# A change to a kernel

A Trainium2 kernel in Tile for eight cores. Each change is traced through the code before it is run; then its result is given, and at the end why.

## The inputs

From the reference program:

~~~python
kernel_name = 'mk_seq_postln_d1_jaxref_r8_c03fac'
~~~

The reference program's inputs, by name, type and shape, before any split over the cores:

~~~text
L0_attn_x: bfloat16 [1, 2048, 128]
L0_attn_Wq: bfloat16 [128, 128]
L0_attn_Wk: bfloat16 [128, 128]
L0_attn_Wv: bfloat16 [128, 256]
L0_attn_Wg: bfloat16 [128, 256]
L0_attn_Wgk1: bfloat16 [128, 16]
L0_attn_Wgk2: bfloat16 [16, 128]
L0_attn_bgk2: bfloat16 [128]
L0_attn_Wo: bfloat16 [256, 128]
L0_attn_g_norm_weight: bfloat16 [64]
L0_ffn_Wr: bfloat16 [128, 8]
L0_ffn_br: bfloat16 [8]
L0_ffn_W1: bfloat16 [8, 128, 512]
L0_ffn_b1: bfloat16 [8, 512]
L0_ffn_W2: bfloat16 [8, 512, 128]
L0_ffn_b2: bfloat16 [8, 128]
~~~

## The kernel

This version passes the check below.

~~~python
from contextlib import ExitStack
import concourse.bass as bass
from concourse import mybir
from concourse.masks import make_identity
ACT = mybir.ActivationFunctionType
OP = mybir.AluOpType
BF = mybir.dt.bfloat16
F32 = mybir.dt.float32
U16 = mybir.dt.uint16
ET = mybir.EngineType
def input_shard_spec():
    return {"L0_attn_x": (None, ("core_a", "core_b", "hbm"), None)}
def kernel(tc, ins, outs):
    nc = tc.nc
    PE, DV, SC, GP, SY = nc.tensor, nc.vector, nc.scalar, nc.gpsimd, nc.sync
    x, out = ins["L0_attn_x"], outs[0]
    def sync_dep(frm, to, why):
        tc.add_manual_dep(frm.ins, to.ins.name, mybir.DependencyInfo(mybir.DependencyClass.Sync, mybir.DependencyReason.DATA), reason=why)
    with tc.sbuf_pool(name="sb", bufs=1) as sb, tc.sbuf_pool(name="wk", bufs=4) as wk, tc.psum_pool(name="psd", bufs=1) as psd, tc.psum_pool(name="ps", bufs=7) as psp:
        def T(shape, dt, name):
            return sb.tile(shape, dt, name=name)
        def PS(shape, dt=F32, name="p"):
            return psp.tile(shape, dt, name=name, tag="ps")
        SC.preload_act_table_set("natural_log_exp_and_others")
        xn = T([128, 2, 128], BF, "xn")
        SY.dma_start(out=xn[:], in_=x[0].rearrange("(p t) d -> p t d", t=2))
        wg1 = T([128, 16], BF, "wg1")
        SC.dma_start(out=wg1[:], in_=ins["L0_attn_Wgk1"][:, :])
        wg2 = T([17, 128], BF, "wg2")
        SY.dma_start(out=wg2[0:16, :], in_=ins["L0_attn_Wgk2"][:, :])
        SC.dma_start(out=wg2[16:17, :], in_=ins["L0_attn_bgk2"][:].unsqueeze(0))
        wkv = T([128, 384], BF, "wkv")
        SY.dma_start(out=wkv[:, 0:128], in_=ins["L0_attn_Wk"][:, :])
        SY.dma_start(out=wkv[:, 128:384], in_=ins["L0_attn_Wv"][:, :])
        wq = T([128, 128], BF, "wq")
        SY.dma_start(out=wq[:], in_=ins["L0_attn_Wq"][:, :])
        wg = T([128, 256], BF, "wg")
        SY.dma_start(out=wg[:], in_=ins["L0_attn_Wg"][:, :])
        wo = T([128, 2, 128], BF, "wo")
        SY.dma_start(out=wo[:], in_=ins["L0_attn_Wo"].rearrange("(j p) d -> p j d", p=128))
        w1 = T([128, 8, 512], BF, "w1")
        w2 = T([128, 8, 4, 128], BF, "w2")
        w1d = ins["L0_ffn_W1"].rearrange("e d h -> d e h")
        w2d = ins["L0_ffn_W2"].rearrange("e (p c) d -> p e c d", c=4)
        SY.dma_start(out=w1[:, 0:4], in_=w1d[:, 0:4])
        gw = T([128, 1], BF, "gw")
        for j in range(2):
            SY.dma_start(out=gw[64 * j:64 * j + 64, :], in_=ins["L0_attn_g_norm_weight"][:].unsqueeze(1))
        wr = T([128, 8], BF, "wr")
        SY.dma_start(out=wr[:], in_=ins["L0_ffn_Wr"][:, :])
        br = T([128, 8], BF, "br")
        SY.dma_start(out=br[:], in_=ins["L0_ffn_br"][:].unsqueeze(0).broadcast_to([128, 8]))
        b1 = T([128, 8, 4], BF, "b1")
        SY.dma_start(out=b1[:], in_=ins["L0_ffn_b1"].rearrange("e (p c) -> p e c", c=4))
        b2 = T([8, 128], BF, "b2")
        SY.dma_start(out=b2[:], in_=ins["L0_ffn_b2"][:, :])
        late = [SY.dma_start(out=w2[:, 0:4], in_=w2d[:, 0:4]),
                SY.dma_start(out=w2[:, 4:8], in_=w2d[:, 4:8]),
                SY.dma_start(out=w1[:, 4:8], in_=w1d[:, 4:8])]
        idb = T([128, 128], BF, "idb")
        U = T([128, 128], BF, "U")
        Cx = T([128, 144], BF, "Cx")
        woT = T([128, 2, 128], BF, "woT")
        xtp = T([128, 2, 128], BF, "xtp")
        nlst, lst = T([128, 128], BF, "nlst"), T([128, 128], BF, "lst")
        nones, ones = T([128, 128], BF, "nones"), T([128, 128], BF, "ones")
        r1 = T([17, 256], BF, "r1")
        hm = T([128, 4, 64], BF, "hm")
        cm = T([128, 8, 4, 16], BF, "cm")
        at = [T([128, 8, 4, 16], BF, f"at{t}") for t in range(2)]
        one1 = T([1, 128], F32, "one1")
        big = T([1, 16], F32, "big")
        lt8, st8 = T([8, 8], F32, "lt8"), T([8, 8], F32, "st8")
        bo = T([128, 128], BF, "bo")
        io8 = T([128, 8], F32, "io8")
        wos = T([128, 2, 144], BF, "wos")
        MA = T([128, 512], BF, "MA")
        MB = T([128, 4, 128], BF, "MB")
        MAk = MA[:, 0:256].rearrange("p (i j) -> p i j", i=4)
        zd = T([128, 512], BF, "zd")
        pdum = psd.tile([128, 512], F32, name="pdum")
        msgt = T([1, 128], F32, "msgt")
        msg = T([128, 64], BF, "msg")
        evt = T([8, 128], F32, "evt")
        every = T([128, 8, 64], BF, "every")
        def tril(m, op, val, pat, base=0, mul=1):
            GP.memset(m[:], val)
            GP.affine_select(out=m[:], in_=m[:], pattern=pat, compare_op=op, fill=0.0, base=base, channel_multiplier=mul)
        def warm(*ns):
            for n in ns:
                PE.matmul(pdum[:, 0:n], lhsT=zd[:, 0:128], rhs=zd[:, 0:n], start=True, stop=True)
        def exp16(o, i):
            SC.activation(o, i, ACT.Exp, scale=-1.0 / 16)
        def mb_cols(i):
            n = 16 * (i + 5)
            DV.tensor_tensor(MB[:, i, 0:n], U[:, 16 * i + 71:16 * i + 72].broadcast_to([128, n]), U[:, 0:n], OP.subtract)
        with tc.manual_schedule(engines={ET.PE, ET.Activation, ET.DVE, ET.Pool}):
            make_identity(nc, idb[:])
            tril(U, OP.is_ge, 1.0, [[1, 128]], mul=-1)
            GP.memset(r1[:], 1.0)
            exchange = ExitStack()
            cc = exchange.enter_context(tc.collective(replica_groups=[list(range(8))], shared_outs=[evt[:], every[:]], sems=2))
            tril(nlst, OP.is_gt, -1.0, [[-1, 128]])
            GP.memset(nones[:], -1.0)
            GP.memset(big[:, 0:8], 0.0)
            GP.memset(big[:, 8:16], 1.0e6)
            tril(lt8, OP.is_gt, 1.0, [[-1, 8]])
            tril(st8, OP.is_gt, 1.0, [[1, 8]], mul=-1)
            tril(lst, OP.is_gt, 1.0, [[-1, 128]])
            GP.memset(ones[:], 1.0)
            GP.memset(one1[:], 1.0)
            GP.memset(hm[:], 0.0)
            for h in range(4):
                GP.memset(hm[32 * h:32 * h + 32, h, :], 1.0)
            tril(cm, OP.is_ge, 1.0, [[16, 8], [0, 4], [1, 16]], mul=-1)
            GP.memset(bo[:], 0.0)
            GP.memset(bo[0:64, 0:64], 1.0 / 64)
            GP.memset(bo[64:128, 64:128], 1.0 / 64)
            GP.tensor_scalar(Cx[:, 0:128], idb[:], -1.0 / 128, None, OP.add)
            GP.iota(io8[:], pattern=[[1, 8]], base=0, channel_multiplier=0, allow_small_or_imprecise_dtypes=True)
            pid = SC.partition_id()
            tri = T([8, 8], F32, "tri")
            bigr = T([1, 8], F32, "bigr")
            DV.memset(zd[:], 0.0)
            DV.memset(MA[:, 0:256], 0.0)
            DV.memset(MB[:], 0.0)
            for t in range(2):
                DV.memset(at[t][:], 0.0)
            for i in range(3):
                mb_cols(i)
            warm(512, 512, 512, 256)
            px = [PS([128, 128], BF, name=f"px{t}") for t in range(2)]
            for t in range(2):
                PE.transpose(px[t][:], xn[:, t, :], idb[:])
            warm(128, 128, 128, 64)
            xt = T([128, 128, 2], BF, "xt")
            xtf = xt[:].rearrange("d p t -> d (p t)")
            DV.tensor_copy(xt[:, :, 0], px[0][:])
            SC.copy(xt[:, :, 1], px[1][:])
            pr = [PS([16, 128], name=f"pr{b}") for b in range(2)]
            for b in range(2):
                PE.matmul(pr[b][:], lhsT=wg1[:], rhs=xtf[:, 128 * b:128 * b + 128], start=True, stop=True)
            warm(128, 128, 128, 64)
            mb_cols(3)
            DV.tensor_copy(MA[:, 384:512], U[:])
            DV.tensor_copy(r1[0:16, 0:128], pr[0][:])
            SC.copy(r1[0:16, 128:256], pr[1][:])
            pz = PS([128, 2, 128], name="pz")
            for b in range(2):
                PE.matmul(pz[:, b, :], lhsT=r1[:, 128 * b:128 * b + 128], rhs=wg2[:], start=True, stop=True)
            for i in range(4):
                n = 16 * (i + 1)
                DV.tensor_tensor(MAk[:, i, 0:n], U[:, 16 * i + 7:16 * i + 8].broadcast_to([128, n]), U[:, 0:n], OP.subtract)
            DV.tensor_tensor(MA[:, 256:384].rearrange("p (i j) -> p i j", i=8), U[:].rearrange("p (i j) -> p i j", i=8),
                             U[:, 7::16].unsqueeze(2).broadcast_to([128, 8, 16]), OP.subtract)
            za = T([128, 2, 128], F32, "za")
            zab = T([128, 2, 128], BF, "zab")
            zm = T([128, 2, 128], BF, "zm")
            SC.activation(tri[:], lt8[:], ACT.Copy, scale=st8[:, bass.ds(pid, 1)])
            SC.copy(bigr[:], big[:, bass.ds(8 - pid, 8)])
            SC.activation(za[:], pz[:], ACT.Abs)
            SC.activation(za[:], za[:], ACT.Exp, scale=-1.0)
            SC.activation(zab[:], za[:], ACT.Ln, bias=1.0)
            DV.tensor_scalar(zm[:], pz[:], -160.0, 0.0, OP.max, OP.min)
            pkv = [PS([128, 384], name=f"pkv{b}") for b in range(2)]
            kv = T([128, 2, 384], BF, "kv")
            for b in range(2):
                PE.matmul(pkv[b][:], lhsT=xtf[:, 128 * b:128 * b + 128], rhs=wkv[:], start=True, stop=True)
            DV.tensor_copy(kv[:, 0, :], pkv[0][:])
            prv = PS([128, 2, 128], name="prv")
            prv2 = PS([128, 128], name="prv2")
            def sums(src, l, o, last):
                kw = dict(start=False, stop=last, skip_group_check=True)
                PE.matmul(prv[:, 0, :], lhsT=l[:], rhs=src[:, 0, :], **kw)
                PE.matmul(prv[:, 1, :], lhsT=l[:], rhs=src[:, 1, :], **kw)
                PE.matmul(prv[:, 0, :], lhsT=o[:], rhs=src[:, 1, :], **kw)
            PE.matmul(prv[:].rearrange("p a b -> p (a b)"), lhsT=zd[:, 0:128], rhs=zd[:, 0:256], start=True, stop=True)
            pk = PS([128, 256], name="pk")
            PE.matmul(pk[:], lhsT=wkv[:, 0:128], rhs=xtf, start=True, stop=True)
            sums(zm, nlst, nones, False)
            PE.matmul(prv2[:], lhsT=nlst[:], rhs=zm[:, 0, :], start=True, stop=False)
            pq = PS([128, 256], name="pq")
            PE.matmul(pq[:], lhsT=wq[:], rhs=xtf, start=True, stop=True)
            sums(zab, lst, ones, True)
            PE.matmul(prv2[:], lhsT=lst[:], rhs=zab[:, 0, :], start=False, stop=True)
            sp = T([128, 2, 128], BF, "sp")
            DV.tensor_tensor(sp[:], zab[:], zm[:], OP.subtract)
            SC.copy(kv[:, 1, :], pkv[1][:])
            erv = T([128, 3, 128], BF, "erv")
            exp16(erv[:, 0:2, :], prv[:])
            kr = T([128, 3, 128], BF, "kr")
            kt = T([128, 256], BF, "kt")
            qs = T([128, 256], BF, "qs")
            SCL = 32.0 ** -0.5
            DV.tensor_copy(kt[:, 0:128], pk[:, 0:128])
            DV.tensor_scalar(qs[:, 0:128], pq[:, 0:128], SCL, None, OP.mult)
            def mm_M(t, part):
                p = PS([128, 512], name=f"pM{t}{part}")
                PE.matmul(p[:], lhsT=sp[:, t, :], rhs=(MB[:].rearrange("p a b -> p (a b)") if part else MA[:]), start=True, stop=True)
                return p
            pM00 = mm_M(0, 0)
            ptot = PS([1, 128], name="ptot")
            for b in range(2):
                PE.matmul(ptot[:], lhsT=ones[:, 0:1], rhs=sp[:, b, :], start=(b == 0), stop=(b == 1))
            DV.tensor_tensor(kr[:, 0:2, :], erv[:, 0:2, :], kv[:, :, 0:128], OP.mult)
            DV.tensor_copy(msgt[:], ptot[:])
            DV.tensor_copy(kt[:, 128:256], pk[:, 128:256])
            pM01 = mm_M(0, 1)
            pS = PS([128, 64], name="pS")
            for b in range(2):
                for h in range(4):
                    PE.matmul(pS[32 * h:32 * h + 32, :], lhsT=kr[:, b, 32 * h:32 * h + 32], rhs=kv[:, b, 128 + 64 * h:192 + 64 * h],
                              start=(b == 0), stop=(b == 1), tile_position=(0, 32 * h))
            DV.tensor_copy(msg[:], pS[:])
            DV.tensor_scalar(qs[:, 128:256], pq[:, 128:256], SCL, None, OP.mult)
            s0, s1 = cc.sems
            inc0 = cc.remote_dma_broadcast_einops(evt[:], msgt[:], remote_sem=s0, repeat="R p f -> S (R p) f")
            inc1 = cc.remote_dma_broadcast_einops(every[:], msg[:], remote_sem=s1, repeat="R p f -> S p R f")
            cc.wait_inc(s0, inc0, acquire=[evt[:]])
            cc.wait_inc(s1, inc1, acquire=[every[:]])
            exchange.close()
            eA = [T([128, 512], BF, f"eA{t}") for t in range(2)]
            eB = [T([128, 4, 128], BF, f"eB{t}") for t in range(2)]
            qh = [T([128, 8, 16], BF, f"qh{t}") for t in range(2)]
            qbd = [T([128, 8, 4, 16], BF, f"qbd{t}") for t in range(2)]
            khe = [T([128, 4, 64], BF, f"khe{t}") for t in range(2)]
            kho = [T([128, 4, 128], BF, f"kho{t}") for t in range(2)]
            stb = T([128, 4, 64], BF, "stb")
            qi = T([128, 128], BF, "qi")
            qc = T([128, 256], BF, "qc")
            po = [PS([128, 2, 128], name=f"po{t}") for t in range(2)]
            def ex(t, p0, p1):
                exp16(eA[t][:], p0[:])
                exp16(eB[t][:].rearrange("p a b -> p (a b)"), p1[:])
            def q_hat(t):
                DV.tensor_tensor(qh[t][:].rearrange("p a b -> p (a b)"), qs[:, 128 * t:128 * t + 128], eA[t][:, 256:384], OP.mult)
            def q_bd(t, eng):
                eng.tensor_tensor(qbd[t][:], qh[t][:].unsqueeze(2).broadcast_to([128, 8, 4, 16]), hm[:, :, 0:16].unsqueeze(1).broadcast_to([128, 8, 4, 16]), OP.mult)
            def k_hat(t):
                DV.tensor_tensor(khe[t][:], eA[t][:, 0:256].rearrange("p (i j) -> p i j", i=4), kt[:, 128 * t:128 * t + 64].unsqueeze(1).broadcast_to([128, 4, 64]), OP.mult)
                DV.tensor_tensor(kho[t][:], eB[t][:], kt[:, 128 * t:128 * t + 128].unsqueeze(1).broadcast_to([128, 4, 128]), OP.mult)
            def scores(t):
                p = PS([128, 8, 4, 16], name=f"pat{t}")
                PE.matmul(p[64:128, 0:4].rearrange("p a b c -> p (a b c)"), lhsT=zd[:, 0:64], rhs=zd[:, 0:256], start=True, stop=True)
                for i in range(4):
                    PE.matmul(p[0:64, i], lhsT=khe[t][:, i, :], rhs=qbd[t][:, i], start=True, stop=True)
                for i in range(4):
                    PE.matmul(p[:, 4 + i], lhsT=kho[t][:, i, :], rhs=qbd[t][:, 4 + i], start=True, stop=True)
                return p
            def select(t, pat):
                DV.copy_predicated(at[t][:], cm[:].bitcast(U16), pat[:])
            def half(t, b):
                return po[t][:].rearrange("p j (i B I b) -> p j i B I b", i=4, B=2, b=2)[:, :, :, b]
            def perm(ap):
                return ap.rearrange("p (a i b t) -> p t i a b", i=4, b=2, t=2)
            def intra(b):
                for t in range(2):
                    for h in range(4):
                        h0 = 64 * (h % 2)
                        PE.matmul(half(t, b)[h0:h0 + 64, h // 2], lhsT=kv[:, b, 128 + 64 * h:192 + 64 * h],
                                  rhs=at[b][:, :, h, :].rearrange("p I (i b t) -> p t i I b", i=4, b=2)[:, t], start=False, stop=False, skip_group_check=True)
            ex(0, pM00, pM01)
            exp16(erv[:, 2, :], prv2[:])
            pM10 = mm_M(1, 0)
            pM11 = mm_M(1, 1)
            ex(1, pM10, pM11)
            pg = PS([128, 2, 2, 128], name="pg")
            for j in range(2):
                for t in range(2):
                    PE.matmul(pg[:, t, j, :], lhsT=wg[:, 128 * j:128 * j + 128], rhs=perm(xtf)[:, t], start=True, stop=True)
            pg = pg[:].rearrange("p t j n -> p t (j n)")
            for t in range(2):
                PE.matmul(po[t][:].rearrange("p a b -> p (a b)"), lhsT=zd[:, 0:128], rhs=zd[:, 0:256], start=True, stop=True)
            q_hat(0)
            k_hat(0)
            q_bd(0, DV)
            GP.tensor_tensor(kr[:, 2, :], erv[:, 2, :], kv[:, 0, 0:128], OP.mult)
            warm(256, 256)
            q_hat(1)
            q_bd(1, DV)
            k_hat(1)
            pw = PS([128, 8], name="pw")
            PE.matmul(pw[:], lhsT=one1[:], rhs=bigr[:], start=True, stop=False)
            PE.matmul(pw[:], lhsT=evt[:], rhs=tri[:], start=False, stop=True)
            GP.tensor_tensor(qi[:], qs[:, 128:256], eA[1][:, 384:512], OP.mult)
            GP.tensor_tensor(qc[:, 0:128], qs[:, 0:128], eA[0][:, 384:512], OP.mult)
            pats0 = scores(0)
            pwo = PS([128, 264], name="pwo")
            for j in range(2):
                PE.matmul(pwo[:, 128 * j:128 * j + 128], lhsT=wo[:, j, :], rhs=idb[:], start=True, stop=True)
            PE.matmul(pwo[:, 256:264], lhsT=Cx[:, 0:128], rhs=wr[:], start=True, stop=True)
            pP = PS([128, 64], name="pP")
            for h in range(4):
                PE.matmul(pP[32 * h:32 * h + 32, :], lhsT=kr[:, 2, 32 * h:32 * h + 32], rhs=kv[:, 0, 128 + 64 * h:192 + 64 * h],
                          start=True, stop=True, tile_position=(0, 32 * h))
            pats1 = scores(1)
            got = PE.matmul(pdum[0:64, 0:64], lhsT=every[:, 7, :], rhs=every[:, 0, :], start=True, stop=True)
            ws = T([128, 8], F32, "ws")
            NDG = 6
            dg = T([128, NDG, 128], BF, "dg")
            wev = T([128, 8 - NDG, 64], BF, "wev")
            sP = T([128, 64], BF, "sP")
            sg = T([128, 2, 256], F32, "sg")
            sgb = T([128, 2, 256], BF, "sgb")
            gt = T([128, 2, 256], BF, "gt")
            SC.activation(sg[:], pg, ACT.Relu, bias=40.0)
            exp16(ws[:], pw[:])
            SC.activation(sg[:], sg[:], ACT.Exp, scale=-1.0, bias=40.0)
            SC.copy(sP[:], pP[:])
            for s in range(NDG, 8):
                SC.activation(wev[:, s - NDG, :], every[:, s, :], ACT.Copy, scale=ws[:, s:s + 1])
            SC.activation(sg[:], sg[:], ACT.Ln, bias=1.0)
            SC.activation(sgb[:], sg[:], ACT.Exp, scale=-1.0)
            GP.affine_select(out=dg[:], in_=ws[:, 0:NDG].unsqueeze(2).broadcast_to([128, NDG, 128]), pattern=[[0, NDG], [-1, 128]], compare_op=OP.is_equal, fill=0.0, base=0, channel_multiplier=1)
            GP.tensor_tensor(stb[:], sP[:].unsqueeze(1).broadcast_to([128, 4, 64]), hm[:], OP.mult)
            GP.tensor_tensor(qc[:, 128:256], qi[:], eA[0][:, 511:512].broadcast_to([128, 128]), OP.mult)
            select(0, pats0)
            warm(256)
            psi = PS([128, 64], name="psi")
            for s in range(8):
                if s < NDG:
                    PE.matmul(psi[:], lhsT=dg[:, s, :], rhs=every[:, s, :], start=(s == 0), stop=False)
                else:
                    PE.matmul(psi[:], lhsT=idb[:], rhs=wev[:, s - NDG, :], start=False, stop=(s == 7))
            intra(0)
            sin = T([128, 4, 64], BF, "sin")
            select(1, pats1)
            DV.tensor_tensor(sin[:], psi[:].unsqueeze(1).broadcast_to([128, 4, 64]), hm[:], OP.mult)
            for t in range(2):
                for j in range(2):
                    PE.matmul(half(t, 1)[:, j], lhsT=stb[:, 2 * j:2 * j + 2, :].rearrange("p a b -> p (a b)"), rhs=perm(qi[:])[:, t], start=False, stop=False, skip_group_check=True)
            intra(1)
            DV.tensor_copy(woT[:].rearrange("p j k -> p (j k)"), pwo[:, 0:256])
            DV.tensor_copy(Cx[:, 128:136], pwo[:, 256:264])
            DV.tensor_tensor(Cx[:, 136:144], pwo[:, 256:264], Cx[:, 128:136], OP.subtract)
            for t in range(2):
                for j in range(2):
                    PE.matmul(po[t][:, j, :], lhsT=sin[:, 2 * j:2 * j + 2, :].rearrange("p a b -> p (a b)"), rhs=perm(qc[:])[:, t], start=False, stop=True, skip_group_check=True)
            pwc = PS([128, 2, 136], name="pwc")
            for j in range(2):
                PE.matmul(pwc[:, j, :], lhsT=woT[:, j, :], rhs=Cx[:, 0:136], start=True, stop=True)
                PE.matmul(pwc[:, j, 128:136], lhsT=woT[:, j, :], rhs=Cx[:, 136:144], start=False, stop=True, skip_group_check=True)
            DV.tensor_tensor(gt[:], sgb[:], pg, OP.mult)
            DV.tensor_scalar(wos[:, :, 0:136], pwc[:], gw[:], None, OP.mult)
            GP.tensor_copy(xtp[:].rearrange("d t (i a b) -> d t i a b", i=4, b=2), xt[:].rearrange("d (a i b) t -> d t i a b", i=4, b=2))
            for d in late:
                sync_dep(d, got, "weights behind the state exchange")
            WIDE = ((0, 1), (1, 1), (3, 1), (4, 1), (5, 1), (7, 1))
            nb1 = T([128, 8, 4], F32, "nb1")
            b1z = T([128, 2 * len(WIDE), 8], BF, "b1z")
            GP.tensor_scalar(nb1[:], b1[:], -1.0, None, OP.mult)
            GP.memset(b1z[:], 0.0)
            for k, (e, c2) in enumerate(WIDE):
                GP.tensor_copy(b1z[:, 2 * k:2 * k + 2, e], b1[:, e, 2 * c2:2 * c2 + 2])
            gtt = gt[:].rearrange("p t (j n) -> p t j n", j=2)
            sq = [T([128, 2, 128], BF, f"sq{t}") for t in range(2)]
            og = [T([128, 2, 128], BF, f"og{t}") for t in range(2)]
            of = [T([128, 2, 128], BF, f"of{t}") for t in range(2)]
            rs = [T([128, 2, 128], BF, f"rs{t}") for t in range(2)]
            pms = [PS([128, 256], name=f"pms{t}") for t in range(2)]
            pa = [PS([128, 144], name=f"pa{t}") for t in range(2)]
            px1 = [PS([128, 128], BF, name=f"px1{t}") for t in range(2)]
            x1 = T([128, 2, 128], F32, "x1")
            x1n = T([128, 2, 128], BF, "x1n")
            x1b = T([128, 2, 128], BF, "x1b")
            sqj = T([128, 2, 128], BF, "sqj")
            ss = T([128, 2], F32, "ss")
            rr = T([128, 2], F32, "rr")
            scr = T([128, 2, 8], F32, "scr")
            mx = T([128, 2, 8], F32, "mx")
            ix = T([128, 2, 8], mybir.dt.uint32, "ix")
            ww = T([128, 2], F32, "ww")
            ed = T([128, 2], F32, "ed")
            we = T([128, 2, 8], F32, "we")
            wt2 = T([128, 2, 8], F32, "wt2")
            web = T([128, 2, 8], BF, "web")
            wtb = T([8, 2, 128], BF, "wtb")
            acc = T([128, 2, 128], F32, "acc")
            bb = T([128, 2, 128], F32, "bb")
            cen = T([128, 2, 128], F32, "cen")
            b2c = T([8, 128], BF, "b2c")
            fin = T([128, 256], BF, "fin")
            st62 = T([128, 2, 6], F32, "st62")
            mv2 = T([128, 2, 2], F32, "mv2")
            rr2 = T([128, 2], F32, "rr2")
            hb, py, ph, ty = [None] * 8, [None] * 8, {}, {}
            psc = pdum[:, 0:16].rearrange("p (t e) -> p t e", t=2)
            pwt = pdum[0:8, 0:256].rearrange("p (t n) -> p t n", t=2)
            pbc = pdum[0:8, 256:384]
            pbb = pdum[:, 256:512].rearrange("p (t d) -> p t d", t=2)
            def w1p(e, c2):
                if hb[e] is None:
                    hb[e] = wk.tile([128, 4, 256], BF, name="hb")
                p = ph[e, c2] = PS([128, 2, 256], name="ph")
                for k2 in range(2):
                    PE.matmul(p[:, k2, :], lhsT=w1[:, e, 2 * c2 + k2::4], rhs=x1bf, start=True, stop=True)
            def ev_act(e, c2, ks=(0, 1)):
                for k2 in ks:
                    c = 2 * c2 + k2
                    SC.activation(hb[e][:, c, :], ph[e, c2][:, k2, :], ACT.Relu, bias=b1[:, e, c:c + 1])
            def ev_dve(e, c2):
                assert (e, c2) in WIDE
                c = slice(2 * c2, 2 * c2 + 2)
                DV.tensor_tensor(hb[e][:, c, :], ph[e, c2][:], nb1[:, e, c].unsqueeze(2).broadcast_to([128, 2, 256]), OP.max)
            def ffn2(e):
                if e < 4:
                    if e % 2 == 0:
                        py[e] = PS([128, 2, 2, 128], name="py")
                        py[e], py[e + 1] = py[e][:, 0], py[e][:, 1]
                else:
                    py[e] = PS([128, 2, 128], name="py")[:]
                for t in range(2):
                    for c in range(4):
                        PE.matmul(py[e][:, t, :], lhsT=hb[e][:, c, 128 * t:128 * t + 128], rhs=w2[:, e, c, :], start=(c == 0), stop=(c == 3))
            def scale(e):
                y = ty[e] = wk.tile([128, 2, 128], F32, name="ty")
                DV.tensor_tensor(y[:], py[e], we[:, :, e:e + 1].broadcast_to([128, 2, 128]), OP.mult)
            def comb(e, first=None):
                if e not in ty:
                    scale(e)
                GP.tensor_tensor(acc[:], (first if first is not None else acc)[:], ty[e][:], OP.add)
            def comb_dve(e):
                for t in range(2):
                    DV.scalar_tensor_tensor(acc2[:, t, :], py[e][:, t, :], we[:, t, e:e + 1], acc2[:, t, :], OP.mult, OP.add)
            def score(t, part):
                c = 128 + 8 * part
                DV.scalar_tensor_tensor(scr[:, t, :], pa[t][:, c:c + 8], rr[:, t:t + 1], scr[:, t, :] if part else br[:], OP.mult, OP.add)
            def top2():
                for t in range(2):
                    DV.max(mx[:, t, :], scr[:, t, :])
                DV.tensor_tensor(ed[:], mx[:, :, 1], mx[:, :, 0], OP.subtract)
            def top2_index():
                for t in range(2):
                    DV.max_index(ix[:, t, :], mx[:, t, :], scr[:, t, :])
                for k, w_ in ((0, we), (1, wt2)):
                    DV.tensor_tensor(w_[:], io8[:].unsqueeze(1).broadcast_to([128, 2, 8]), ix[:, :, k:k + 1].broadcast_to([128, 2, 8]), OP.is_equal)
            def weights():
                DV.tensor_scalar(ww[:], ed[:], 1.0, None, OP.add)
                DV.tensor_tensor(wt2[:], wt2[:], ed[:].unsqueeze(2).broadcast_to([128, 2, 8]), OP.mult)
                DV.reciprocal(ww[:], ww[:])
                DV.tensor_tensor(we[:], we[:], wt2[:], OP.add)
                DV.tensor_tensor(we[:], we[:], ww[:].unsqueeze(2).broadcast_to([128, 2, 8]), OP.mult)
                GP.tensor_copy(web[:], we[:])
            def bias_const():
                PE.matmul(pbc, lhsT=idb[0:8, 0:8], rhs=b2[:], start=True, stop=False)
                for k in range(len(WIDE)):
                    e, c2 = WIDE[k]
                    for k2 in range(2):
                        PE.matmul(pbc, lhsT=b1z[:, 2 * k + k2, :], rhs=w2[:, e, 2 * c2 + k2, :], start=False, stop=(k == len(WIDE) - 1 and k2 == 1))
            def bias2():
                for t in range(2):
                    PE.matmul(pwt[:, t, :], lhsT=web[:, t, :], rhs=idb[:], start=True, stop=True)
                SC.copy(wtb[:], pwt)
            def bias2_mm():
                for t in range(2):
                    PE.matmul(pbb[:, t, :], lhsT=wtb[:, t, :], rhs=b2c[:], start=True, stop=True)
            def bias2_add():
                DV.tensor_tensor(bb[:], x1[:], pbb, OP.add)
            SC.activation(sq[0][:], po[0][:], ACT.Square)
            SC.activation(sq[1][:], po[1][:], ACT.Square)
            DV.tensor_tensor(og[0][:], gtt[:, 0], po[0][:], OP.mult)
            DV.tensor_tensor(og[1][:], gtt[:, 1], po[1][:], OP.mult)
            for t in range(2):
                PE.matmul(pms[t][:], lhsT=bo[:], rhs=sq[t][:].rearrange("p a b -> p (a b)"), start=True, stop=True)
            for t in range(2):
                PE.matmul(pa[t][:], lhsT=xtp[:, t, :], rhs=Cx[:], start=True, stop=False)
            warm(512, 512)
            DV.scalar_tensor_tensor(wos[:, :, 136:144], pwc[:, :, 128:136], gw[:], wos[:, :, 128:136], OP.mult, OP.subtract)
            for t in range(2):
                SC.activation(pms[t][:], pms[t][:], ACT.Ln, bias=1e-5)
            for t in range(2):
                SC.activation(rs[t][:].rearrange("p a b -> p (a b)"), pms[t][:], ACT.Exp, scale=-0.5)
                DV.tensor_tensor(of[t][:], og[t][:], rs[t][:], OP.mult)
                for j in range(2):
                    PE.matmul(pa[t][:], lhsT=of[t][:, j, :], rhs=wos[:, j, :], start=False, stop=(j == 1))
                if t == 0:
                    warm(256)
            warm(512)
            bias_const()
            for t in range(2):
                SC.activation(sqj[:, t, :], pa[t][:, 0:128], ACT.Square, accum_out=ss[:, t:t + 1])
            SC.activation(rr[:], ss[:], ACT.Ln, scale=1.0 / 128, bias=1e-5)
            SC.activation(rr[:], rr[:], ACT.Exp, scale=-0.5)
            DV.tensor_scalar(x1n[:, 0, :], pa[0][:, 0:128], rr[:, 0:1], None, OP.mult)
            SC.activation(x1n[:, 1, :], pa[1][:, 0:128], ACT.Copy, scale=rr[:, 1:2])
            for t in range(2):
                PE.transpose(px1[t][:], x1n[:, t, :], idb[:])
            score(0, 0)
            score(1, 0)
            score(0, 1)
            DV.tensor_copy(x1b[:, 0, :], px1[0][:])
            SC.copy(b2c[:], pbc)
            SC.copy(x1b[:, 1, :], px1[1][:])
            x1bf = x1b[:].rearrange("p a b -> p (a b)")
            score(1, 1)
            top2()
            for t in range(2):
                SC.activation(x1[:, t, :], pa[t][:, 0:128], ACT.Copy, scale=rr[:, t:t + 1])
            w1p(0, 0)
            ev_act(0, 0)
            w1p(0, 1)
            ev_dve(0, 1)
            SC.activation(ed[:], ed[:], ACT.Exp)
            w1p(1, 0)
            ev_act(1, 0)
            w1p(1, 1)
            top2_index()
            ev_dve(1, 1)
            w1p(2, 0)
            ev_act(2, 0)
            weights()
            w1p(2, 1)
            ev_act(2, 1)
            ffn2(0)
            w1p(3, 1)
            ev_dve(3, 1)
            w1p(3, 0)
            ev_act(3, 0)
            ffn2(1)
            w1p(4, 1)
            ev_dve(4, 1)
            bias2()
            w1p(4, 0)
            ev_act(4, 0)
            scale(0)
            scale(1)
            GP.tensor_tensor(acc[:], ty[0][:], ty[1][:], OP.add)
            ffn2(2)
            w1p(5, 0)
            ev_act(5, 0)
            bias2_mm()
            bias2_add()
            GP.tensor_tensor(acc[:], acc[:], bb[:], OP.add)
            ffn2(3)
            comb(2)
            comb(3)
            w1p(5, 1)
            ev_dve(5, 1)
            w1p(6, 0)
            ev_act(6, 0)
            ffn2(4)
            scale(4)
            acc2 = ty[4]
            w1p(7, 1)
            ev_dve(7, 1)
            w1p(6, 1)
            ev_act(6, 1)
            ffn2(5)
            w1p(7, 0)
            ev_act(7, 0)
            comb_dve(5)
            for t in range(2):
                DV.tensor_tensor(acc[:, t, :], acc2[:, t, :], acc[:, t, :], OP.add)
            acc2 = acc
            ffn2(6)
            comb_dve(6)
            py7 = [PS([128, 128], name=f"py7{t}") for t in range(2)]
            for t in range(2):
                for c in (2, 3, 0, 1):
                    PE.matmul(py7[t][:], lhsT=hb[7][:, c, 128 * t:128 * t + 128], rhs=w2[:, 7, c, :], start=(c == 2), stop=(c == 1))
                DV.scalar_tensor_tensor(acc[:, t, :], py7[t][:], we[:, t, 7:8], acc[:, t, :], OP.mult, OP.add)
            for t in range(2):
                DV.bn_stats(st62[:, t, :], acc[:, t, :])
            for t in range(2):
                DV.bn_aggr(mv2[:, t, :], st62[:, t, :])
            SC.activation(rr2[:], mv2[:, :, 1], ACT.Ln, bias=1e-5)
            SC.activation(rr2[:], rr2[:], ACT.Exp, scale=-0.5)
            for t in range(2):
                DV.tensor_scalar(cen[:, t, :], acc[:, t, :], mv2[:, t, 0:1], None, OP.subtract)
            DV.tensor_scalar(fin[:, 0:128], cen[:, 0, :], rr2[:, 0:1], None, OP.mult)
            SC.activation(fin[:, 128:256], cen[:, 1, :], ACT.Copy, scale=rr2[:, 1:2])
        ev = [T([128, 512], BF, f"ev{i}") for i in range(4)]
        od = out[0].rearrange("(q i b) d -> i q (b d)", i=4, b=4)
        with tc.collective(replica_groups=[list(range(8))], shared_outs=[e[:] for e in ev], sems=4) as cc:
            for i in range(4):
                inc = cc.remote_dma_broadcast_einops(ev[i][:], fin[32 * i:32 * i + 32, :], remote_sem=cc.sems[i], repeat="R (a b) f -> S (R a) (b f)", sizes={"b": 2})
                cc.wait_inc(cc.sems[i], inc, acquire=[ev[i][:]])
        for i in range(4):
            SY.dma_start(out=od[i], in_=ev[i][:])
~~~

## The check

Each version is built for the chip and then run in the instruction-level simulator with its race detector on. The run must end, and the outputs must be finite and agree with the reference within bounds. A version can fail by a data race, a semaphore race, a deadlock, NaN or inf, wrong values, a read of memory that it has not written, or a refusal by the build. The simulator fills memory that was never written with NaN and refuses most reads of bytes that still belong to an earlier tile. Tile gives a tile its slot at its first write; tiles of one tag take their slots in the order in which the code first writes them, while other ready work may be reordered; a deadlock over slots is found when the kernel is built. The race detector takes semaphore waits and drains, with what follows from them, as order. Queue order serves between TensorE's matmuls and transposes, except in the row-tile case below; on another engine it does not order a compute instruction's write after an earlier compute instruction's read, whatever the distance. It also counts as data races, when nothing orders them, two engines on one PSUM bank and 32-partition quadrant, reads included; two matmuls from different row tiles of one tiling mode into one bank and quadrant; and two Pool instructions in which different Q7 cores both read or both write the same 16 partitions, the cores being counted from each operand's start partition. A wait on an engine's compute instruction covers its earlier compute instructions. Most reads of SBUF or PSUM bytes last written under another tensor's name are refused, padding included.

## Change 1, to the kernel above

~~~diff
--- before.py
+++ after.py
@@ -279,9 +279,9 @@
             q_hat(1)
             q_bd(1, DV)
             k_hat(1)
-            pw = PS([128, 8], name="pw")
-            PE.matmul(pw[:], lhsT=one1[:], rhs=bigr[:], start=True, stop=False)
-            PE.matmul(pw[:], lhsT=evt[:], rhs=tri[:], start=False, stop=True)
+            pw = PS([128, 16], name="pw")
+            PE.matmul(pw[:, 0:8], lhsT=one1[:], rhs=bigr[:], start=True, stop=False)
+            PE.matmul(pw[:, 0:8], lhsT=evt[:], rhs=tri[:], start=False, stop=True)
             GP.tensor_tensor(qi[:], qs[:, 128:256], eA[1][:, 384:512], OP.mult)
             GP.tensor_tensor(qc[:, 0:128], qs[:, 0:128], eA[0][:, 384:512], OP.mult)
             pats0 = scores(0)
@@ -304,7 +304,7 @@
             sgb = T([128, 2, 256], BF, "sgb")
             gt = T([128, 2, 256], BF, "gt")
             SC.activation(sg[:], pg, ACT.Relu, bias=40.0)
-            exp16(ws[:], pw[:])
+            exp16(ws[:], pw[:, 0:8])
             SC.activation(sg[:], sg[:], ACT.Exp, scale=-1.0, bias=40.0)
             SC.copy(sP[:], pP[:])
             for s in range(NDG, 8):
@@ -332,22 +332,24 @@
             intra(1)
             DV.tensor_copy(woT[:].rearrange("p j k -> p (j k)"), pwo[:, 0:256])
             DV.tensor_copy(Cx[:, 128:136], pwo[:, 256:264])
+            DV.tensor_tensor(gt[:, 0], sgb[:, 0], pg[:, 0], OP.mult)
             DV.tensor_tensor(Cx[:, 136:144], pwo[:, 256:264], Cx[:, 128:136], OP.subtract)
             for t in range(2):
                 for j in range(2):
                     PE.matmul(po[t][:, j, :], lhsT=sin[:, 2 * j:2 * j + 2, :].rearrange("p a b -> p (a b)"), rhs=perm(qc[:])[:, t], start=False, stop=True, skip_group_check=True)
-            pwc = PS([128, 2, 136], name="pwc")
+            wom = T([128, 2], F32, "wom")
             for j in range(2):
-                PE.matmul(pwc[:, j, :], lhsT=woT[:, j, :], rhs=Cx[:, 0:136], start=True, stop=True)
-                PE.matmul(pwc[:, j, 128:136], lhsT=woT[:, j, :], rhs=Cx[:, 136:144], start=False, stop=True, skip_group_check=True)
-            DV.tensor_tensor(gt[:], sgb[:], pg, OP.mult)
-            DV.tensor_scalar(wos[:, :, 0:136], pwc[:], gw[:], None, OP.mult)
+                PE.matmul(pw[:, 8 + j:9 + j], lhsT=woT[:, j, :], rhs=ones[:, 0:1], start=True, stop=True)
+            DV.tensor_scalar(wom[:], pw[:, 8:10], 1.0 / 128, None, OP.mult)
+            DV.tensor_tensor(gt[:, 1], sgb[:, 1], pg[:, 1], OP.mult)
             GP.tensor_copy(xtp[:].rearrange("d t (i a b) -> d t i a b", i=4, b=2), xt[:].rearrange("d (a i b) t -> d t i a b", i=4, b=2))
             for d in late:
                 sync_dep(d, got, "weights behind the state exchange")
             WIDE = ((0, 1), (1, 1), (3, 1), (4, 1), (5, 1), (7, 1))
             nb1 = T([128, 8, 4], F32, "nb1")
             b1z = T([128, 2 * len(WIDE), 8], BF, "b1z")
+            gwf = T([128, 1], F32, "gwf")
+            GP.tensor_copy(gwf[:], gw[:])
             GP.tensor_scalar(nb1[:], b1[:], -1.0, None, OP.mult)
             GP.memset(b1z[:], 0.0)
             for k, (e, c2) in enumerate(WIDE):
@@ -357,6 +359,7 @@
             og = [T([128, 2, 128], BF, f"og{t}") for t in range(2)]
             of = [T([128, 2, 128], BF, f"of{t}") for t in range(2)]
             rs = [T([128, 2, 128], BF, f"rs{t}") for t in range(2)]
+            pwc = PS([128, 2, 8], name="pwc")
             pms = [PS([128, 256], name=f"pms{t}") for t in range(2)]
             pa = [PS([128, 144], name=f"pa{t}") for t in range(2)]
             px1 = [PS([128, 128], BF, name=f"px1{t}") for t in range(2)]
@@ -458,14 +461,21 @@
                 DV.tensor_tensor(bb[:], x1[:], pbb, OP.add)
             SC.activation(sq[0][:], po[0][:], ACT.Square)
             SC.activation(sq[1][:], po[1][:], ACT.Square)
+            for t in range(2):
+                PE.matmul(pms[t][:], lhsT=bo[:], rhs=sq[t][:].rearrange("p a b -> p (a b)"), start=True, stop=True)
+                if t == 0:
+                    for j in range(2):
+                        for part in range(2):
+                            PE.matmul(pwc[:, j, :], lhsT=woT[:, j, :], rhs=Cx[:, 128 + 8 * part:136 + 8 * part], start=(part == 0), stop=(part == 1))
             DV.tensor_tensor(og[0][:], gtt[:, 0], po[0][:], OP.mult)
+            for j in range(2):
+                DV.tensor_scalar(wos[:, j, 0:128], wo[:, j, :], wom[:, j:j + 1], gwf[:], OP.subtract, OP.mult)
+            DV.tensor_scalar(wos[:, :, 128:136], pwc[:], gw[:], None, OP.mult)
             DV.tensor_tensor(og[1][:], gtt[:, 1], po[1][:], OP.mult)
-            for t in range(2):
-                PE.matmul(pms[t][:], lhsT=bo[:], rhs=sq[t][:].rearrange("p a b -> p (a b)"), start=True, stop=True)
             for t in range(2):
                 PE.matmul(pa[t][:], lhsT=xtp[:, t, :], rhs=Cx[:], start=True, stop=False)
             warm(512, 512)
-            DV.scalar_tensor_tensor(wos[:, :, 136:144], pwc[:, :, 128:136], gw[:], wos[:, :, 128:136], OP.mult, OP.subtract)
+            DV.scalar_tensor_tensor(wos[:, :, 136:144], pwc[:], gw[:], wos[:, :, 128:136], OP.mult, OP.subtract)
             for t in range(2):
                 SC.activation(pms[t][:], pms[t][:], ACT.Ln, bias=1e-5)
             for t in range(2):
~~~

### Trace

1. Hunks in order.
   - (a) `pw` grows from [128,8] to [128,16] in pool tag `ps` (7 slots, one bank each). The two old matmuls go to columns 0:8.
   - (b) `exp16` reads `pw[:, 0:8]`.
   - (c) `gt` is split in two halves. The 136-wide `pwc` and its matmuls leave. `wom` [128,2] F32 appears, from two one-column matmuls into `pw[:, 8:10]`. `wos[:, :, 0:136]` is no longer written there.
   - (d) `gwf`, F32, is copied from `gw` on Pool.
   - (e) `pwc` becomes [128,2,8].
   - (f) The `pms` matmuls move ahead of `og`, with four `pwc` matmuls between `pms[0]` and `pms[1]`. `wos` is filled on VectorE in two column ranges.
   - (g) The last `wos` slice reads `pwc[:]`.

2. Does the longer life of `pw` starve the seven `ps` slots? First writes from `pM10` on run `pM10, pM11, pg, po0, po1, pw, pat0, pwo, pP, pat1, psi`. At `pat0` the live set is the first seven. `pwo` and `pP` take the slots of `pM10` and `pM11`, which `ex(1, pM10, pM11)` releases. Then `pg, po0, po1, pw, pat0, pwo, pP` are live: seven. Before the change `pw` could be released by `exp16` in time for `pat1`; now it is held to `wom`.
   - So `pat1` waits for either `SC.copy(sP[:], pP[:])` or `select(0, pats0)`.
   - ScalarE before the `sP` copy needs `pg` and `pw`, and both are produced on the PE queue ahead of `scores(1)`. VectorE before `select(0)` has `q_hat`, `q_bd`, `k_hat` and the `pats0` matmuls as its needs, all earlier.
   - Neither path needs `pat1`, so the PE stalls for a time and goes on.

3. The next taker is `psi`. With `pat1` placed, one of `pat0` and `pP` is left over, and it is released by an instruction that needs nothing from `psi`: `select(0)` stands ahead of the `sin` operation on VectorE, and the `sP` copy stands ahead of `wev` on ScalarE. Live afterwards: `pg, po0, po1, pw, pat1, pwo, psi`, seven again.

4. Late takers: `pms0, pwc, pms1, pa0, pa1`. Only `po0` and `po1` must still be alive, so five slots have to come free. The releases are `select(1)` for `pat1`, the `sin` operation for `psi`, the `Cx[:, 136:144]` subtraction for `pwo`, `wom` for `pw`, and `gt[:, 1]` for `pg`. All five stand on VectorE before `og[0]` and before the new `wos` operations that need `pwc`.
   - `wom` needs the `pw[:, 8 + j:9 + j]` matmuls. Those stand on the PE after the closing `po` matmuls, and need `woT` and `sin`, both earlier on VectorE.
   - `px1` then takes slots that `og`, or later readers of `pms`, release; the PE operations that those readers need come before it. No cycle appears.

5. Is VectorE's wait for `pwc` circular? `DV.tensor_scalar(wos[:, :, 128:136], pwc[:], ...)` waits for PE matmuls that read `woT` and `Cx[:, 128:144]`, both written earlier on VectorE, and that follow `pms[0]`, which needs `sq[0]`. `sq[0]` is ScalarE work on finished `po[0]`. `og` is not needed by any of them. The order closes.

6. The accumulation bits of `pw`. Columns 0:8 finish with `stop=True`, and `exp16` reads them. Column 8 is then written with `start=True, stop=True`, and column 9 likewise. The Trainium skill's PSUM page says that such a first matmul clears bits over the whole 2 KiB bank and its written quadrants, not data. Column 8 gets no later addition, so its value stands while column 9 clears its bit. Columns 10:16 are never read.

7. Can the PE write `pw[:, 8:9]` while ScalarE reads `pw[:, 0:8]`? Both lie in one bank and all quadrants. The reader writes `ws`, which feeds `dg` and `wev`, hence `psi`, hence `sin`, hence the `po` matmuls that precede the new writes on the PE. The read is complete by then through data alone, and Tile also tracks the bank within the tensor.

8. `pwc` bits: j=0 part 0 starts, part 1 adds; j=1 part 0 clears the bank, by which time the j=0 pair is complete; part 1 adds on columns 8:16. No group stays open across a clear. `pms[0]` is another tile in another bank, with its own group closed.

9. Values. `pwo[:, 128j:...]` is the transpose of `wo[:, j, :]`, so `woT` has partition d and column k. The product of `lhsT=woT[:, j, :]` with `ones[:, 0:1]` gives, in partition k, the sum over d of `wo[k, j, d]`; 1/128 makes it the row mean. The old columns 0:128 were `wo` times (identity − 1/128), which is `wo` minus that mean. The new `(wo - wom) * gwf` is the same, row by row.

10. Router columns: `pwc` now accumulates `woT` with `Cx[:, 128:136]` and with `Cx[:, 136:144]`. That is the same sum that old columns 128:136 held. `wos[:, :, 128:136]` and the residue in 136:144 follow unchanged. All 144 columns of `wos` have a writer before the `of` matmuls: 0:128 for j = 0 and 1, then 128:136, then 136:144. `Cx` is still complete for `pa`.

11. Operand legality. `tensor_scalar` takes two pointer scalars, `wom[:, j:j + 1]` and `gwf[:]`; the skill's Vector page requires one dtype for both, and both are F32. Input, scalars and output all start at partition 0 in SBUF. The [128,2,8] operations have a single PSUM input. `gt[:, 0]`, `sgb[:, 0]` and `pg[:, 0]` are each [128,256], since `pg` was rebound to `p t (j n)`. The one-column matmul has K=128, M=128, N=1 with bf16 operands and F32 output.

12. `gwf` writer: `GP.tensor_copy(gwf[:], gw[:])` comes after two DMAs that fill partitions 0:64 and 64:128 of `gw`. Its Pool predecessors need only `xt`, `qi`, `sP` and `ws`, so VectorE's wait for it ends. Both operands start at partition 0, so each core keeps its own sixteen partitions. `wo` is DMA-filled and not rewritten.

13. VectorE and ScalarE on shared banks: `pg` is read by the `Relu` and then by the two `gt` halves, ordered by `sg`, `sgb`. `po` reads by `sq` and `og` are a same-bank pair of one tensor, which Tile orders. The moved `pms` matmuls touch neither.

14. Weighing: no access without a writer, no slot cycle, equal algebra and legal scalars. The riskiest new access is the late write to `pw[:, 8:10]`, with the tile held through `pat1`; `SC.copy(sP[:], pP[:])` frees the slot, and the `ws`–`psi`–`sin` chain orders the bank. The forecast is a pass, with a small remainder for slot placement.

Verdict before the run: it passes the check (chance of passing: 88 in 100).

### Result

The version passed the check.

## Why change 1 passed

A near version read memory that it had not written, or went out of bounds:

~~~text
concourse.bass_interp.WorkerFailure: Worker process crashed during simulation: 1 (exit code 1), 2 (exit code 1), 3 (exit code 1), 4 (exit code 1), 5 (exit code 1), 6 (exit code 1), 7 (exit code 1), 8 (exit code 1)
Worker 1 raised RuntimeError: Attempt to read data for psum tensor pwc_483 (id: 28) accessed memory that's potentially conflicting with
- psi_417 (line 23, id: 27)
(The other workers' errors are in this exception's `raised`, and on stderr.)
~~~

From that version to this one:

~~~diff
--- before.py
+++ after.py
@@ -462,4 +462,10 @@
             SC.activation(sq[0][:], po[0][:], ACT.Square)
             SC.activation(sq[1][:], po[1][:], ACT.Square)
+            for t in range(2):
+                PE.matmul(pms[t][:], lhsT=bo[:], rhs=sq[t][:].rearrange("p a b -> p (a b)"), start=True, stop=True)
+                if t == 0:
+                    for j in range(2):
+                        for part in range(2):
+                            PE.matmul(pwc[:, j, :], lhsT=woT[:, j, :], rhs=Cx[:, 128 + 8 * part:136 + 8 * part], start=(part == 0), stop=(part == 1))
             DV.tensor_tensor(og[0][:], gtt[:, 0], po[0][:], OP.mult)
             for j in range(2):
@@ -467,10 +473,4 @@
             DV.tensor_scalar(wos[:, :, 128:136], pwc[:], gw[:], None, OP.mult)
             DV.tensor_tensor(og[1][:], gtt[:, 1], po[1][:], OP.mult)
-            for t in range(2):
-                PE.matmul(pms[t][:], lhsT=bo[:], rhs=sq[t][:].rearrange("p a b -> p (a b)"), start=True, stop=True)
-                if t == 0:
-                    for j in range(2):
-                        for part in range(2):
-                            PE.matmul(pwc[:, j, :], lhsT=woT[:, j, :], rhs=Cx[:, 128 + 8 * part:136 + 8 * part], start=(part == 0), stop=(part == 1))
             for t in range(2):
                 PE.matmul(pa[t][:], lhsT=xtp[:, t, :], rhs=Cx[:], start=True, stop=False)
~~~

The easiest place to break was the new early read `DV.tensor_scalar(wos[:, :, 128:136], pwc[:], gw[:], None, OP.mult)`. Its dependency on the PE follows the order in which the code is written. It therefore needs the four matmuls into `pwc[:, j, :]` to stand above it.

They do. Under `if t == 0`, after `pms[0]`, `PE.matmul(pwc[:, j, :], ...)` fills columns 0:8 for j = 0 and 1, and only then do `og[0]` and the `wos` operations follow.

The near version had the same loop below that read and below `og[1]`. Its `pwc[:]` read came with no earlier write under that name, so the bytes still belonged to the previous holder of the bank. The message says just that: a read for `pwc_483` conflicts with `psi_417`. It names the tensors and not the instruction. That first `tensor_scalar` is the likely reader, since the other read, `scalar_tensor_tensor`, stands below the matmuls in both versions. The check's rule that most reads of a tile's bytes are refused while they belong to an earlier tile decides it, and the message shows it.

The other risk closes as well. `pw` stays live until `wom`, and `SC.copy(sP[:], pP[:])` or `select(0, pats0)` frees a slot for `pat1`.

On a chip. No chip run of this version is shown, and a pass in the simulator leaves that open.

The trace in hindsight. The forecast was right. Step 5 comes nearest to the deciding fact: it has VectorE wait for the `pwc` matmuls, but asks only whether that wait is circular, not whether the matmuls are written above the read. Step 1 records the move "ahead of `og`" without using it, and step 14 names `pw[:, 8:10]` as riskiest instead.
Step 12 is false in "need only `xt`, `qi`, `sP` and `ws`": the earlier Pool operations also read `erv`, `kv`, `qs` and `eA`, as in `GP.tensor_tensor(kr[:, 2, :], erv[:, 2, :], kv[:, 0, 0:128], OP.mult)`. Those are all produced before, so its conclusion stands.
The seven-slot counts in steps 2 to 4 recount correctly, and the run settles that doubt.

To carry over. When a change moves a consumer of a PSUM tile earlier in Tile code, check that the matmuls writing that tile are written above its first read, not only that the waits form no cycle.
